# A change to a kernel

A Trainium2 kernel in Tile. Each change is traced through the code before it is run; then its result is given, and at the end why.

## The inputs

From the reference program:

~~~python
kernel_name = 'mk_conv_attn_hybrid_d4_conv_nchw96_8ba86c'
~~~

The reference program's inputs, by name, type and shape:

~~~text
x: float32 [4, 96, 64, 64]
L0_conv_ln_g: float32 [2, 96]
L0_conv_ln_b: float32 [2, 96]
L0_conv_in_w: float32 [2, 96, 384]
L0_conv_conv_w: float32 [2, 192, 4]
L0_conv_conv_b: float32 [2, 192]
L0_conv_xproj_w: float32 [2, 192, 38]
L0_conv_dt_w: float32 [2, 6, 192]
L0_conv_dt_b: float32 [2, 192]
L0_conv_A_log: float32 [2, 192, 16]
L0_conv_Dp: float32 [2, 192]
L0_conv_out_w: float32 [2, 192, 96]
L0_conv_gp_w: float32 [96, 96]
L0_conv_gp_b: float32 [96]
L0_conv_fus_w: float32 [96, 192]
L0_conv_fus_b: float32 [96]
L0_conv_bn_g: float32 [96]
L0_conv_bn_b: float32 [96]
L1_conv_conv_w: float32 [96, 1, 7, 7]
L1_conv_conv_b: float32 [96]
L1_conv_ln_g: float32 [96]
L1_conv_ln_b: float32 [96]
L1_conv_w1: float32 [96, 384]
L1_conv_b1: float32 [384]
L1_conv_w2: float32 [384, 96]
L1_conv_b2: float32 [96]
L1_conv_layer_scale: float32 [96, 1, 1]
L2_attn_Wqkv: float32 [96, 288]
L2_attn_bqkv: float32 [288]
L2_attn_Wff: float32 [96, 96]
L2_attn_bff: float32 [96]
L2_ffn_W1: float32 [384, 96]
L2_ffn_b1: float32 [384]
L2_ffn_W2: float32 [96, 384]
L2_ffn_b2: float32 [96]
L3_attn_w1: float32 [192, 96]
L3_attn_bn1_gamma: float32 [192]
L3_attn_bn1_beta: float32 [192]
L3_attn_bn1_mean: float32 [192]
L3_attn_bn1_var: float32 [192]
L3_attn_r: float32 [192, 192]
L3_attn_i: float32 [192, 192]
L3_attn_rb: float32 [192]
L3_attn_ib: float32 [192]
L3_attn_w2: float32 [96, 192]
L3_attn_bn2_gamma: float32 [96]
L3_attn_bn2_beta: float32 [96]
L3_attn_bn2_mean: float32 [96]
L3_attn_bn2_var: float32 [96]
L3_ffn_W1: float32 [384, 96]
L3_ffn_b1: float32 [384]
L3_ffn_W2: float32 [96, 384]
L3_ffn_b2: float32 [96]
~~~

## The kernel

This version passes the check below. Parts that the changes do not touch are left out, as marked.

~~~python
from contextlib import ExitStack
import numpy as np
import concourse.bass as bass
import concourse.tile as tile
from concourse import mybir
from concourse.masks import make_identity
F32 = mybir.dt.float32
F16 = mybir.dt.float16
F8 = mybir.dt.float8e5
BF16 = mybir.dt.bfloat16
AF = mybir.ActivationFunctionType
ALU = mybir.AluOpType
PSUM = bass.MemoryType.PSUM
DRAM = bass.MemoryType.DRAM
B, C, HW, L = 4, 96, 64, 4096
NT = B * L
T = 1024
NSC = L // T
MB = 512
EPS = 1e-5
DIN, NST, DTR = 192, 16, 6
HID = 384
N1, N2, NF = 128, 32, 192
# ... lines 24 to 41 left out
class Net:
# ... lines 43 to 57 left out
    def consts(self, ctx):
        tc, nc, ins = self.tc, self.nc, self.ins
        pool = ctx.enter_context(tc.tile_pool(name="const", bufs=1))
# ... lines 61 to 71 left out
        self.center = pool.tile([C, C], F32, name="center")
        nc.vector.tensor_scalar_add(self.center, self.ident[:C, :C], -1.0 / C)
        self.stats = pool.tile([C, NT // MB, 6], F32, name="stats")
        self.osc = pool.tile([C, 1], F32, name="osc")
        self.osh = pool.tile([C, 1], F32, name="osh")
    def layer0(self, dram, scratch):
        tc, nc, ins = self.tc, self.nc, self.ins
        x_in = ins["x"]
        with ExitStack() as ctx:
            cp = ctx.enter_context(tc.tile_pool(name="l0c", bufs=1))
            psum = ctx.enter_context(tc.tile_pool(name="l0p", bufs=2, space=PSUM))
            psum_x = ctx.enter_context(tc.tile_pool(name="l0x", bufs=2, space=PSUM))
            psum_y = ctx.enter_context(tc.tile_pool(name="l0y", bufs=1, space=PSUM))
# ... lines 85 to 90 left out
            def small(rows, cols):
                return psum.tile([128, MB], F32, name="w_ps", tag="ps")[:rows, :cols]
# ... lines 93 to 109 left out
            with tc.tile_pool(name="l0s", bufs=1) as wk:
# ... lines 111 to 116 left out
                rows = wk.tile([C + 1, 2 * 4 * DIN], F32, name="conv_taps")
                for a in range(0, 2 * 4 * DIN, MB):
                    ps = small(C + 1, MB)
                    nc.tensor.matmul(ps, one, row[:, a : a + MB], start=True, stop=True)
                    nc.scalar.copy(rows[:, a : a + MB], ps)
                rows = rows.rearrange("p (i k d) -> p i k d", i=2, k=4)
# ... lines 123 to 125 left out
                for i in range(2):
                    nc.vector.tensor_scalar_mul(aug[:, :C], self.ident[:C, :C], self.v(f"ln_g{i}"))
                    nc.vector.tensor_copy(aug[:, C:], self.v(f"ln_b{i}"))
                    ps = small(C + 1, HID)
                    nc.tensor.matmul(ps, aug, in_w[:, i], start=True, stop=True)
                    for k in range(4):
                        nc.vector.tensor_mul(
                            w_x[:, i, :, k, :],
                            ps[:, :DIN].rearrange("p (h c) -> p h c", h=2),
                            rows[:, i, k].rearrange("p (h c) -> p h c", h=2),
# ... lines 136 to 144 left out
                for h in range(2):
                    ps = small(C, C)
                    nc.tensor.matmul(ps, owt[:, h * C : (h + 1) * C], fus[:, 0, :], start=True, stop=True)
                    nc.vector.tensor_copy(fo[:, h, :], ps)
            wk = ctx.enter_context(tc.tile_pool(name="l0w", bufs=1))
# ... lines 150 to 158 left out
            xd = dram.tile([C, B, T], F32, name="xd")
            halves = [slice(a, a + MB) for a in range(0, T, MB)]
            AHEAD = 3
            def tile_ps(rows=C):
                return psum.tile([128, MB], F32, name="ps", tag="ps")[:rows]
# ... lines 164 to 169 left out
            def global_pool():
# ... lines 171 to 179 left out
                ps = small(C, B)
                nc.tensor.matmul(ps, gpw, pool4, start=True, stop=True)
                gp = cp.tile([C, B], F32, name="gp")
                nc.scalar.activation(gp, ps, AF.Relu, scale=1.0 / L, bias=self.v("gp_b"))
                yield
                ps = small(C, B)
# ... lines 186 to 192 left out
            def first_stage(k):
                b, s, i = items[k]
                m = made[k]
                steps = {}
                def at_slot(t):
                    def keep(f):
                        steps.setdefault(t - 24, []).append(f)
# ... lines 200 to 208 left out
                def _():
                    m["ps"] = [tile_ps(), tile_ps()]
                    for at, ps in zip(halves, m["ps"]):
                        nc.tensor.matmul(ps, self.center, m["xn"][:, at], start=True, stop=True)
                @at_slot(-5)
                def _():
                    m["sq"] = wk.tile([C, T], F32, name="sq", tag="sq")
                    for at, ps in zip(halves, m["ps"]):
                        nc.scalar.activation(m["sq"][:, at], ps, AF.Square)
                        nc.scalar.copy(n[:C, 3 + at.start : 3 + at.stop], ps)
                @at_slot(-4)
                def _():
                    m["ps"] = [tile_ps(), tile_ps()]
# ... lines 222 to 235 left out
                def conv(o, at):
# ... lines 237 to 241 left out
                    m["xc", o, at.start] = ps
                def evict(o, at):
                    nc.scalar.copy(m["xc"][:, o, at], m["xc", o, at.start])
                units = [(o, at) for o in range(2) for at in halves]
                for t, unit in enumerate(units):
                    at_slot(t - 1)(lambda unit=unit: conv(*unit))
                    if t == 0:
                        at_slot(0)(lambda: m.update(xc=wk.tile([C, 2, T], F32, name="xc", tag="xc", bufs=2)))
                    at_slot(t)(lambda unit=unit: evict(*unit))
                @at_slot(3)
                def _():
                    nc.scalar.activation(m["xc"], m["xc"], AF.Silu)
# ... lines 254 to 257 left out
                def _():
                    m["ps"] = [tile_ps(128), tile_ps(128)]
                    for at, ps in zip(halves, m["ps"]):
                        for h in range(2):
                            nc.tensor.matmul(
                                ps[:nb], xproj[:, i, h], m["xc"][:, h, at], start=h == 0, stop=h == 1
                            )
                @at_slot(7)
                def _():
                    for at, ps in zip(halves, m["ps"]):
                        nc.scalar.copy(r3[:32, at], ps[:32])
                        nc.scalar.copy(dbl[:nb, at], ps[:nb])
                    cd = m["cd"] = dram.tile([2 * NST, T], F32, name="cd", tag="cd", bufs=2)
# ... lines 271 to 274 left out
                def next_part(r):
                    rows = slice(32 * r + 32, 32 * r + 64)
                    for at, ps in zip(halves, m["ps"]):
                        nc.scalar.copy(r3[rows, at], ps[rows])
# ... lines 279 to 282 left out
                    m["ps"] = [tile_ps(), tile_ps()]
                    for at, ps in zip(halves, m["ps"]):
                        nc.tensor.matmul(ps, dtw[:, i, h * C : (h + 1) * C], dbl[:, at], start=True, stop=True)
                def dt_out(h):
                    if h == 0:
                        m["delta"] = wk.tile([C, 2, T], F32, name="delta", tag="delta")
                    for at, ps in zip(halves, m["ps"]):
                        nc.scalar.copy(m["delta"][:, h, at], ps)
# ... lines 291 to 299 left out
                    m["ps"] = [tile_ps(), tile_ps()]
# ... lines 301 to 303 left out
                def z_out(o):
                    if o == 0:
                        m["z"] = wk.tile([C, 2, T], F32, name="z", tag="z", bufs=2)
                    for at, ps in zip(halves, m["ps"]):
                        nc.scalar.copy(m["z"][:, o, at], ps)
# ... lines 309 to 313 left out
                def _():
                    m["dd"], m["ud"] = [], []
                    for h in range(2):
                        d = dram.tile([C, T], F32, name=f"dd{h}", tag=f"dd{h}", bufs=2)
                        nc.sync.dma_start(d, m["delta"][:, h])
                        m["dd"].append(d)
                def du(h):
                    u = wk.tile([C, T], F32, name="du", tag="du")
                    nc.gpsimd.tensor_mul(u, m["delta"][:, h], m["xc"][:, h])
                    d = dram.tile([C, T], F32, name=f"ud{h}", tag=f"ud{h}", bufs=2)
# ... lines 324 to 341 left out
                return steps
# ... lines 343 to 360 left out
            half = [(0, 0), (0, 1), (0, 2), (3, 0), (1, 0), (1, 1), (1, 2), (3, 1), (2, 0), (2, 1), (3, 2), (2, 2)]
            order = [(h, g, j) for h in range(2) for g, j in half]
# ... lines 363 to 370 left out
            def rep(m):
                k, t = divmod(m, NTL)
# ... lines 373 to 376 left out
            def exp(m):
                k, t = divmod(m, NTL)
# ... lines 379 to 386 left out
            def times_b(m):
                k, t = divmod(m, NTL)
# ... lines 389 to 391 left out
            def scan(m, x, u):
                k, t = divmod(m, NTL)
                b, s, i = items[k]
                h, g, j = order[t]
                if on_pool(m):
                    u = made[k].pop(("u", t))
# ... lines 398 to 402 left out
                nc.vector.tensor_tensor_scan(hs[:, 1:], made[k].pop(("da", t)), u, 0.0 if s == 0 else st, ALU.mult, ALU.add)
            def times_c(m):
                k, t = divmod(m, NTL)
                hs = made[k]["hs", t]
                nc.gpsimd.tensor_mul(hs[:, :T], hs[:, 1:], made[k]["crep", order[t][1]])
            def keep_state(m):
                k, t = divmod(m, NTL)
                b, s, i = items[k]
                col = column(t)
                if s < NSC - 1:
                    nc.scalar.copy(state[:, b, i, col : col + 1], made[k]["hs", t][:, T:])
            def start_y(k, h):
                y = made[k]["y"] = psum_y.tile([C, T], F32, name="y", tag="y")
                mm(y, dp[:, items[k][2], h], made[k]["xc"][:, h])
# ... lines 417 to 430 left out
            def project(k):
                b, s, i = items[k]
                x, z = made[k]["x"], made[k]["z"]
                for at in halves:
                    ps = made[k]["out", at.start] = tile_ps()
                    nc.tensor.matmul(ps, fus[:, 0] if i else self.ident[:C, :C], x[:, at], start=True, stop=False)
                    for h in range(2):
                        w = fo[:, h] if i else out_w[:, 0, h]
                        nc.tensor.matmul(ps, w, z[:, h, at], start=False, stop=h == 1)
            def finish(k):
                b, s, i = items[k]
                o = wk.tile([C, T], F32, name="o", tag="sq")
                a = b * L + s * T
                for at in halves:
                    ps = made[k]["out", at.start]
                    if i == 0:
                        nc.scalar.copy(o[:, at], ps)
# ... lines 448 to 454 left out
            with tc.manual_schedule(engines=engines):
# ... lines 456 to 458 left out
                for m in range(first, last + 8):
                    k, t = divmod(m, NTL)
                    if 0 <= m < last:
                        scan(m, *xu)
                    if 0 <= m + 1 < last:
                        if on_pool(m + 1):
                            exp(m + 1)
                        elif on_pool(m):
# ... lines 467 to 475 left out
                    for k0 in range(max(k - 1, 0), min(k + 1, len(items))):
                        for h0 in range(2):
                            at, o = m - 24 * k0 - 12 * h0, 12 * h0
                            if at == 4:
                                start_y(k0, h0)
# ... lines 481 to 487 left out
                            if at == 14:
                                gate(k0, h0)
                            if at == 13 and h0 == 1:
                                made[k0]["x"] = load_x(*items[k0])
                            if at == 16 and h0 == 1:
                                project(k0)
                            if at == 17 and h0 == 1:
# ... lines 495 to 506 left out
    def consts2(self, wk, small):
# ... lines 508 to 516 left out
        ps = small(128, 4)
# ... lines 518 to 533 left out
        self.ffn = {}
        for k in ("f2", "f3"):
            a = wk.tile([C, HID], F32, name="w1raw", tag="raww1")
            nc.sync.dma_start(a, ins[f"{k}_w1"])
            w1 = pool.tile([C, HID], F8, name=f"{k}w1q")
            nc.vector.tensor_copy(w1, a, saturate=False)
            a = wk.tile([128, 3, C], F32, name="w2raw", tag="raww2")
            nc.sync.dma_start(a, ins[f"{k}_w2"])
            w2 = pool.tile([128, 3, C], F8, name=f"{k}w2q")
            nc.vector.tensor_copy(w2, a, saturate=False)
            b1 = pool.tile([128, 3], F32, name=f"{k}b1q")
            b2 = pool.tile([C, 1], F32, name=f"{k}b2q")
            for b, src in ((b1, self.v128(f"{k}_b1", 0, 3)), (b2, self.v(f"{k}_b2"))):
                q = wk.tile(list(b.shape), F8, name="bq", tag=f"bq{b.shape[0]}{k}")
                nc.vector.tensor_copy(q, src, saturate=False)
                nc.vector.tensor_copy(b, q)
            self.ffn[k] = (w1, w2, b1, b2)
        self.a_w1 = load("a_w1", [C + 1, NF])
        rows = wk.tile([C + 1, 4, NF], F32, name="bn1_rows")
        nc.sync.dma_start(rows, ins["bn1_rows"].partition_broadcast(C + 1))
        s1 = wk.tile([C + 1, NF], F32, name="bn1_s")
        nc.scalar.activation(s1, rows[:, 3, :], AF.Sqrt, bias=self.eps[: C + 1])
        nc.vector.reciprocal(s1, s1)
        nc.vector.tensor_mul(s1, s1, rows[:, 0, :])
        nc.vector.tensor_mul(self.a_w1[:C], self.a_w1[:C], s1[:C])
        shift = wk.tile([C + 1, NF], F32, name="bn1_b")
        nc.vector.tensor_mul(shift, s1, rows[:, 2, :])
        nc.vector.tensor_sub(self.a_w1[C:], rows[C:, 1, :], shift[C:])
# ... lines 562 to 564 left out
        self.b2 = pool.tile([C, 1], F32, name="bn2_b")
        nc.vector.tensor_mul(self.b2, self.s2, self.v("m2"))
        nc.vector.tensor_sub(self.b2, self.v("be2"), self.b2)
# ... lines 568 to 572 left out
        for half in range(2):
            ps = small(C, C)
            nc.tensor.matmul(ps, raw[:, half * C : (half + 1) * C], gain, start=True, stop=True)
            nc.vector.tensor_copy(self.a_w2[:, half], ps)
        self.dft1 = load("dft1", [N1, 2 * 65])
# ... lines 578 to 580 left out
    def layer1(self, scratch, t):
        tc, nc, ins = self.tc, self.nc, self.ins
        NR = L // 128
        GC = 4
        engines = {mybir.EngineType.PE, mybir.EngineType.DVE, mybir.EngineType.Activation, mybir.EngineType.Pool}
        with ExitStack() as ctx:
            xpool = ctx.enter_context(tc.tile_pool(name="l1x", bufs=1))
            xt = xpool.tile([128, C, B, NR + 4], F32, name="xt")
            cb = xpool.tile([C, 1], F32, name="cb")
            with (
                tc.manual_schedule(engines=engines),
                tc.tile_pool(name="l1a", bufs=1) as wk,
                tc.tile_pool(name="l1ap", bufs=1, space=PSUM) as psum,
            ):
                for at in (slice(0, 2), slice(NR + 2, NR + 4)):
                    nc.gpsimd.memset(xt[:, :, :, at], 0.0)
                def tokens(b, s):
                    at = slice(b * L + s * T, b * L + (s + 1) * T)
# ... lines 599 to 604 left out
                def turn(b, s):
                    for h in range(2):
                        ps = psum.tile([128, 4, C], F32, name="xt_ps", tag="xt", bufs=4)
                        for d in range(4):
                            a = b * L + s * T + (4 * h + d) * 128
# ... lines 610 to 614 left out
                        else:
                            nc.scalar.copy(dst, ps)
# ... lines 617 to 622 left out
                ps = psum.tile([128, 4, C], F32, name="cb_ps", tag="xt", bufs=4)[:C, 0, :1]
                nc.tensor.matmul(ps, self.center, self.v("c_b"), start=True, stop=True)
# ... lines 625 to 635 left out
                def small(rows, cols):
                    ps = psum.tile([128, 4, C], F32, name="w_ps", tag="xt", bufs=4)
                    return ps.rearrange("p a c -> p (a c)")[:rows, :cols]
                x2 = [outer(0)]
                for g in range(C // GC):
                    if g == 8:
                        self.consts2(wk, small)
# ... lines 643 to 645 left out
                    ps = psum.tile([128, GC, B, NR], F32, name="cv_ps", tag="cv", bufs=4)
# ... lines 647 to 656 left out
                    else:
                        nc.scalar.copy(dst, ps)
            wk = ctx.enter_context(tc.tile_pool(name="l1w", bufs=1))
            psum = ctx.enter_context(tc.tile_pool(name="l1p", bufs=1, space=PSUM))
            acc, sq, xc, g = {}, {}, {}, {}
            def back(i):
                ps = psum.tile([C, 4, 128], F32, name="tp_ps", tag="tp")
                b, r = divmod(4 * i, NR)
# ... lines 665 to 668 left out
            def centered(i):
                ps = psum.tile([C, MB], F32, name="xc_ps", tag="ln", bufs=2)
                nc.tensor.matmul(ps, self.center, acc.pop(i), start=True, stop=True)
                sq[i] = wk.tile([C, MB], F32, name="sq", tag="sq", bufs=6)
                nc.scalar.activation(sq[i], ps, AF.Square, bias=cb)
                xc[i] = wk.tile([C, MB], F32, name="xc", tag="xc", bufs=9)
                nc.vector.tensor_scalar_add(xc[i], ps, cb)
            def normed(i):
                ps = psum.tile([C, MB], F32, name="v_ps", tag="ln", bufs=2)
                nc.tensor.matmul(ps, self.ones, sq.pop(i), start=True, stop=True)
                rs = wk.tile([C, MB], F32, name="rs", tag="rs", bufs=3)
                nc.scalar.activation(rs, ps, AF.Ln, scale=1.0 / C, bias=self.eps[:C])
                nc.scalar.activation(rs, rs, AF.Exp, scale=-0.5)
                nc.gpsimd.tensor_mul(xc[i], xc[i], rs)
            def hidden(i):
                g[i] = wk.tile([128, 3, MB], F32, name="g", tag="g", bufs=3)
                n = xc.pop(i)
                for m in range(3):
                    ps = psum.tile([128, MB], F32, name="g_ps", tag="g", bufs=4)
                    nc.tensor.matmul(ps, self.c_w1[:, m * 128 : (m + 1) * 128], n, start=True, stop=True)
                    nc.scalar.activation(g[i][:, m, :], ps, AF.Gelu, bias=self.c_b1[:, m : m + 1])
            def out(i):
                ps = psum.tile([C, MB], F32, name="m_ps", tag="m")
                for m in range(3):
                    nc.tensor.matmul(ps, self.c_w2[:, m, :], g[i][:, m, :], start=m == 0, stop=m == 2)
                g.pop(i)
                td = t[:, i * MB : (i + 1) * MB]
                nc.vector.scalar_tensor_tensor(td, ps, self.c_b2, td, ALU.add, ALU.add)
            n = NT // MB
            with tc.manual_schedule(engines=engines):
                for i in range(4):
                    back(i)
                    if i:
                        centered(i - 1)
                centered(3)
                for i in range(0, n, 4):
                    nc.scalar.preload_act_table_set(ACT_EXP_LN)
                    more = i + 4 < n
                    for d in range(4):
                        normed(i + d)
                        if more:
                            back(i + 4 + d)
                    hidden(i)
                    for d in range(4):
                        if more:
                            centered(i + 4 + d)
                        if d < 3:
                            hidden(i + d + 1)
                        out(i + d)
    def norm_steps(self, t, wk, psum):
# ... lines 719 to 726 stand in the diff
            ps = psum.tile([C, MB], F32, name="v_ps", tag="v")
            nc.tensor.matmul(ps, self.ones, sq.pop(i), start=True, stop=True)
            r = rs[i] = wk.tile([C, MB], F32, name="rs", tag="rs", bufs=3)
            nc.scalar.activation(r, ps, AF.Ln, scale=1.0 / C, bias=self.eps[:C])
            nc.scalar.activation(r, r, AF.Exp, scale=-0.5)
# ... lines 732 to 748 stand in the diff
                nc.gpsimd.memset(h[C:], 1.0)
                hs.append(h)
            ht, gram, g = {}, {}, {}
            def block(i):
                b, s = divmod(i, NB)
                return hs[b % 2][:, s * MB : (s + 1) * MB]
            def turn(i):
                h = block(i)
                ps = psum.tile([128, 4, C + 1], F32, name="ht_ps", tag="ht")
                for d in range(4):
                    nc.tensor.matmul(
                        ps[:, d], h[:, d * 128 : (d + 1) * 128], self.ident[: C + 1, : C + 1], start=True, stop=True
                    )
                ht[i] = wk.tile([128, 4, C + 1], F32, name="ht", tag="hts", bufs=2)
                nc.scalar.copy(ht[i], ps)
            def products(i):
                b, s = divmod(i, NB)
                if s == 0:
                    gram[b] = psum.tile([C + 1, C + 1], F32, name="gram", tag="gram")
                h = ht.pop(i)
                for d in range(4):
                    nc.tensor.matmul(
                        gram[b], h[:, d], h[:, d], start=s == 0 and d == 0, stop=s == NB - 1 and d == 3
                    )
# ... lines 773 to 779 stand in the diff
                def one():
                    m["g"] = wk.tile([C + 1, C + 1], F32, name="grams", tag="grams")
                    nc.scalar.copy(m["g"], gram.pop(b))
                def two():
                    m["p"], ps = small(m["g"], self.wkv[:, :C], C + 1, "gk")
                    nc.scalar.copy(m["p"], ps)
                def three():
                    m["m"], ps = small(self.wkv[:, C:], m["p"], C, "kv")
                    nc.vector.tensor_mul(m["m"], ps, self.mask)
                def four():
                    m["w"], ps = small(m["m"], self.wff, C, "mw")
                    nc.scalar.copy(m["w"], ps)
                def five():
                    g[b], ps = small(self.wqt, m["w"], C + 1, "g")
                    nc.scalar.copy(g[b], ps)
                return [one, two, three, four, five]
            def out(i):
                ps = psum.tile([C, MB], F32, name="o_ps", tag="o")
# ... lines 798 to 812 stand in the diff
                        steps = weights((j - 4) // NB)
                else:
                    for f in steps[:1]:
                        f()
                    steps = steps[1:]
                if 0 <= j - 3 < n:
                    turn(j - 3)
# ... lines 820 to 830 stand in the diff
            wk = ctx.enter_context(tc.tile_pool(name=f"{k}w", bufs=2))
            psum = ctx.enter_context(tc.tile_pool(name=f"{k}p", bufs=1, space=PSUM))
# ... lines 833 to 882 stand in the diff
        units = [(b, half) for b in range(B) for half in range(2)]
        its = [(u, g) for u in range(len(units)) for g in range(0, CG, G)]
        with ExitStack() as ctx:
# ... lines 886 to 893 stand in the diff
            def misc(rows):
                return pln.tile([128, MB], F32, name="m_ps", tag="m", bufs=2)[:rows]
            def norm1(b, a, kept):
                ps = misc(C)
                x = t[:, b * L + a : b * L + a + MB]
                nc.tensor.matmul(ps, self.ones, x, start=True, stop=True)
                nc.vector.scalar_tensor_tensor(h[:C, a : a + MB], ps, -1.0 / C, x, ALU.mult, ALU.add)
                kept[a] = wk.tile([C, MB], F32, name="ln_sq", tag="sq", bufs=2)
                nc.scalar.activation(kept[a], h[:C, a : a + MB], AF.Square)
# ... lines 903 to 909 stand in the diff
            def norm(b):
                kept = {}
                steps = [lambda a=a: norm1(b, a, kept) for a in range(0, L, MB)]
                steps2 = [lambda a=a: norm2(a, kept) for a in range(0, L, MB)]
                order = steps[:1]
# ... lines 915 to 934 stand in the diff
                for d in range(G):
                    a = d % 3 * 2 * K1
                    nc.tensor.matmul(ps[:, d // 3, a : a + 2 * K1], hh[u][:, g + d], self.dft1, start=True, stop=True)
                pp = []
                for k in range(2):
                    p = wk.tile([128, G, 2, K1], F32, name=f"p{k}", tag=f"p{k}")
                    nc.vector.tensor_mul(
                        p.rearrange("p (a g) r k -> p a g (r k)", a=2),
                        ps[:, :, : 6 * K1].rearrange("p a (g k) -> p a g k", g=3),
                        self.twid[:, k : k + 1, None, :].to_broadcast([128, 2, 3, 2 * K1]),
                    )
                    pp.append(p)
                f[i] = wk.tile([128, 2, G, K1], F32, name="f", tag="f", bufs=2)
                for r in range(2):
                    nc.gpsimd.tensor_add(f[i][:, r], pp[0][:, :, r, :], pp[1][:, :, 1 - r, :])
            def over_n2(i):
                u, g = its[i]
                cg = units[u][1] * CG + g
                fr, fi = (f[i][:, r].rearrange("p g k -> p (g k)") for r in range(2))
                f.pop(i)
                xr, xi = (pln.tile([128, MB], F32, name=f"x{r}_ps", tag=f"x{r}")[:, : G * K1] for r in "ri")
                nc.tensor.matmul(xi, bc, fi, start=True, stop=False)
                nc.tensor.matmul(xi, nbs, fr, start=False, stop=True)
                nc.tensor.matmul(xr, bc, fr, start=True, stop=False)
                nc.tensor.matmul(xr, bs, fi, start=False, stop=True)
                ec = wk.tile([128, 2, G, K1], F32, name="ec", tag="ec")
                coef = self.v128("id", 0, 96).rearrange("p (k g) -> p k g", k=2)[:, :, cg : cg + G]
                nc.vector.tensor_mul(
                    ec,
                    xi.rearrange("p (o g k) -> p o g k", o=1, g=G).to_broadcast([128, 2, G, K1]),
                    coef[:, :, :, None].to_broadcast([128, 2, G, K1]),
                )
                v = av[i] = wk.tile([128, 4, G, K1], F32, name="av", tag="av", bufs=2)
                for d in range(G):
                    at = slice(d * K1, (d + 1) * K1)
                    for k, (w, bias) in enumerate((("rd", "rb"), ("id", "ib"))):
                        nc.scalar.activation(
                            v[:, k, d], xr[:, at], AF.Identity, scale=self.v128(w, cg + d), bias=self.v128(bias, cg + d)
                        )
                nc.gpsimd.tensor_add(v[:, 2:4], v[:, 0:2], ec)
                nc.gpsimd.tensor_sub(v[:, 0:2], v[:, 0:2], ec)
            def fold(i):
                u, g = its[i]
                v = av.pop(i)
                nc.scalar.activation(v[:, 1:3], v[:, 1:3], AF.Relu)
                z = zz[i] = wk.tile([128, G, 3, K1 - 1], F32, name="zz", tag="zz", bufs=2)
                if g == 0:
                    z64[u] = wk.tile([128, 2, CG], F32, name="z64", tag="z64", bufs=2)
                for k, (one, two, op) in enumerate(((0, 2, ALU.add), (3, 1, ALU.subtract))):
                    nc.vector.scalar_tensor_tensor(
                        z[:, :, 1 + k], v[:, one, :, : K1 - 1], 0.0, v[:, two, :, : K1 - 1], ALU.max, op
                    )
                    nc.vector.scalar_tensor_tensor(
                        z64[u][:, k, g : g + G], v[:, one, :, K1 - 1], 0.0, v[:, two, :, K1 - 1], ALU.max, op
                    )
                nc.scalar.mul(z[:, :, 0], z[:, :, 2], -1.0)
            def over_k2(i):
                u, g = its[i]
                z = zz.pop(i)
                if g == 0:
                    bt[u] = wk.tile([N1, N2, C], F32, name="bt", tag="bt", bufs=2)
                for e in range(0, G, 3):
                    ps = pln.tile([N1, 3, 128], F32, name="i1_ps", tag="i1", bufs=2)
                    for d in range(3):
                        zd = z[:, e + d].rearrange("p k m -> p (k m)")
                        nc.tensor.matmul(ps[:, d], zd[:, 64:], bc, start=True, stop=False)
                        nc.tensor.matmul(ps[:, d], zd[:, :128], bs, start=False, stop=True)
                    nc.scalar.copy(
                        bt[u].rearrange("p n (g c) -> p g n c", c=4)[:, g + e : g + e + 3],
                        ps.rearrange("p g (n c) -> p g n c", c=4),
                    )
            def row64(u):
                ps = misc(CG)[:, :128]
                for k in range(2):
                    nc.tensor.matmul(ps, z64[u][:, k], self.dft64[:, k], start=k == 0, stop=k == 1)
                r = wk.tile([CG, N2, 4], F32, name="r64", tag="r64", bufs=2)
                nc.scalar.copy(r, ps.rearrange("p (n c) -> p n c", c=4))
                d = dram.tile([1, N2 * C], F32, name="d64", tag="d64", bufs=2)
# ... lines 1013 to 1019 stand in the diff
                    nc.tensor.matmul(ps[:, d], bt[u][:, n + d], gt[:, d], start=True, stop=True)
                kept[u, n] = wk.tile([C, MB], F32, name="ys", tag="ys", bufs=2)
                nc.scalar.copy(kept[u, n], ps.rearrange("p n a -> p (n a)"))
            def w2(u, n, kept):
                b, half = units[u]
                ps = misc(C)
                nc.tensor.matmul(ps, self.a_w2[:, half, :], kept.pop((u, n)), start=True, stop=True)
                ps = ps.rearrange("p (n a) -> p n a", n=4)
                td = ft[b][:, n : n + 4]
                if half == 0:
                    nc.vector.scalar_tensor_tensor(td, ps, self.b2, td, ALU.add, ALU.add)
                else:
# ... lines 1032 to 1040 stand in the diff
                    main, fill = [], []
                    ub, k = divmod(j - 2 * PER, PER)
                    if j < len(its):
                        main.append(lambda j=j: over_n1(j))
                    blocks = [(ub, n) for n in (8 * k, 8 * k + 4)] if 0 <= ub < len(units) else []
                    if 2 <= j < len(its) + 2:
                        main.append(lambda j=j: fold(j - 2))
                    if blocks:
                        main.append(lambda: over_k1(*blocks[0], kept))
                    if 1 <= j < len(its) + 1:
                        main.append(lambda j=j: over_n2(j - 1))
                    if blocks:
                        main.append(lambda: (w2(*blocks[0], kept), over_k1(*blocks[1], kept)))
                    if 3 <= j < len(its) + 3:
                        main.append(lambda j=j: over_k2(j - 3))
                    if blocks:
                        main.append(lambda: w2(*blocks[1], kept))
# ... lines 1058 to 1071 stand in the diff
                        take = -(-len(fill) // left)
                        for f1 in fill[:take]:
                            f1()
                        fill, left = fill[take:], left - 1
def build(tc, ins, out):
    net = Net(tc, ins, out)
    with ExitStack() as ctx:
        dram = ctx.enter_context(tc.tile_pool(name="dram", bufs=1, space=DRAM))
        scratch = dram.tile([C, NT], F32, name="scratch")
        net.consts(ctx)
        net.layer0(dram, scratch)
        net.pool2 = ctx.enter_context(tc.tile_pool(name="const2", bufs=1))
# ... lines 1084 to 1092 stand in the diff
def _constants():
    f32 = np.float32
    p, k = np.arange(128), np.arange(C)
    sel_b = np.stack([(k[:, None] % 32 == 4 * g + p[None] // 32) for g in range(4)], 1)
    sel_r = (p[:, None] % 32 == p[None, :32]).astype(f32)
    part = np.zeros((C, 2, C))
    for r in range(2):
        for q in range(r + 1, 3):
            part[32 * r : 32 * r + 32, r, 32 * q : 32 * q + 32] = -np.eye(32)
    mask = ((k[:, None] // 16 == k[None] // 16) * 0.25).astype(f32)
    a, k1 = np.arange(N1), np.arange(65)
    th = 2 * np.pi * np.outer(a, k1) / N1
    dft1 = np.concatenate([np.cos(th), -np.sin(th)], 1) / 64
    th = 2 * np.pi * np.outer(np.repeat(np.arange(N2), 4), k1) / L
    tre, tim = np.cos(th), -np.sin(th)
    twid = np.stack([np.concatenate([tre, tre], 1), np.concatenate([tim, -tim], 1)], 1)
    m = np.arange(N2)
    th = 2 * np.pi * np.outer(m, m) / N2
    eye = np.eye(4)
    bc, bs = np.kron(np.cos(th), eye), np.kron(np.sin(th), eye)
    dft2 = np.concatenate([-bs, bc, bs], 1)
    th = np.pi * np.outer(2 * m + 1, m) / N2
    dft64 = np.stack([np.kron(np.cos(th), eye), np.kron(-np.sin(th), eye)], 1)
    k1 = np.arange(64)
    tok = 32 * a[None] + m[:, None]
    th = 2 * np.pi * (k1[:, None, None] * tok[None] % L) / L
    idft = np.concatenate([np.cos(th), -np.sin(th)], 0) / 64
    idft[64] = (1 - 2 * (a % 2)) / 64
    idft[[0, 64]] /= 2
    return {
        "sel_b": sel_b.astype(f32),
        "part": part.astype(f32),
        "sel_r": sel_r,
        "mask": mask,
        "dft1": dft1.astype(f32),
        "twid": twid.astype(f32),
        "dft2": dft2.astype(f32),
        "dft64": dft64.astype(f32),
        "idft": idft.astype(f32),
    }
def _bands(w):
    y, x = np.meshgrid(np.arange(2), np.arange(HW), indexing="ij")
    y, x = y.reshape(-1), x.reshape(-1)
    dx = x[:, None] - x[None] + 3
    bands = np.zeros((C, 4, 128, 128), np.float32)
    for k, pairs in enumerate(((-1,), (0,), (1,), (-2, 2))):
        for j in pairs:
            dy = 2 * j + y[:, None] - y[None] + 3
# ... lines 1141 to 1143 left out
def _lay_out(i):
# ... lines 1145 to 1155 left out
    v96 |= {"c_b": c["conv_b"], "c_ln_g": c["ln_g"], "c_ln_b": c["ln_b"], "c_b2": c["b2"], "c_ls": c["layer_scale"]}
# ... lines 1157 to 1161 left out
    for k, v in (("c_b1", c["b1"]), ("f2_b1", f["L2_ffn_b1"]), ("f3_b1", f["L3_ffn_b1"])):
# ... lines 1163 to 1171 left out
    arrays = {
        "x": f["x"].reshape(B, C, L),
# ... lines 1174 to 1185 left out
        "c_w1": c["w1"],
        "c_w2": c["w2"].reshape(3, 128, C).transpose(1, 0, 2),
# ... lines 1188 to 1192 left out
        "a_w1": np.concatenate([a["w1"].T, np.zeros((1, NF), np.float32)], 0),
        "a_w2": a["w2"],
    }
    for k in ("f2", "f3"):
        w = f"L{k[1]}_ffn_"
# ... lines 1198 to 1201 left out
def kernel(**inputs):
# ... lines 1203 to 1210 left out
    out = nc.dram_tensor("out", (B, C, L), F32, kind="ExternalOutput").ap()
# ... lines 1212 to 1215 left out
~~~

## The check

Each version is built for the chip and then run in the instruction-level simulator with its race detector on. The run must end, and the outputs must be finite and agree with the reference within bounds. A version can fail by a data race, a semaphore race, a deadlock, NaN or inf, wrong values, a read of memory that it has not written, or a refusal by the build. The simulator fills memory that was never written with NaN and refuses most reads of bytes that still belong to an earlier tile. Tile gives a tile its slot at its first write; tiles of one tag take their slots in the order in which the code first writes them, while other ready work may be reordered; a deadlock over slots is found when the kernel is built. The race detector takes semaphore waits and drains, with what follows from them, as order. Queue order serves between TensorE's matmuls and transposes, except in the row-tile case below; on another engine it does not order a compute instruction's write after an earlier compute instruction's read, whatever the distance. It also counts as data races, when nothing orders them, two engines on one PSUM bank and 32-partition quadrant, reads included; two matmuls from different row tiles of one tiling mode into one bank and quadrant; and two Pool instructions in which different Q7 cores both read or both write the same 16 partitions, the cores being counted from each operand's start partition. A wait on an engine's compute instruction covers its earlier compute instructions. Most reads of SBUF or PSUM bytes last written under another tensor's name are refused, padding included.

## Change 1, to the kernel above

~~~diff
--- before.py
+++ after.py
@@ -719,8 +719,9 @@
         nc = self.nc
         xc, sq, rs = {}, {}, {}
         def center(i):
+            a = i * MB % NT
             xc[i] = psum.tile([C, MB], F32, name="xc_ps", tag="xc", bufs=3)
-            nc.tensor.matmul(xc[i], self.center, t[:, i * MB : (i + 1) * MB], start=True, stop=True)
+            nc.tensor.matmul(xc[i], self.center, t[:, a : a + MB], start=True, stop=True)
             sq[i] = wk.tile([C, MB], F32, name="sq", tag="sq", bufs=3)
             nc.scalar.activation(sq[i], xc[i], AF.Square)
         def scale(i):
@@ -732,17 +733,19 @@
         def norm(i, out, **kw):
             nc.vector.tensor_mul(out, xc.pop(i), rs.pop(i), **kw)
         return center, scale, norm
-    def attention(self, t):
+    def layer2(self, t, h3):
         tc, nc = self.tc, self.nc
         NB = L // MB
         n = B * NB
         engines = {mybir.EngineType.PE, mybir.EngineType.DVE, mybir.EngineType.Activation, mybir.EngineType.Pool}
         with ExitStack() as ctx:
-            wk = ctx.enter_context(tc.tile_pool(name="atw", bufs=1))
-            psum = ctx.enter_context(tc.tile_pool(name="atp", bufs=1, space=PSUM))
+            wk = ctx.enter_context(tc.tile_pool(name="l2w", bufs=1))
+            psum = ctx.enter_context(tc.tile_pool(name="l2p", bufs=1, space=PSUM))
             tc.keep_in_program_order(nc.scalar.preload_act_table_set(ACT_EXP_LN))
             ctx.enter_context(tc.manual_schedule(engines=engines))
             center, scale, norm = self.norm_steps(t, wk, psum)
+            hidden, project, xq = self.ffn_steps("f2", t, wk, psum, ("ht", "gram", "small", "o"))
+            nc.gpsimd.memset(h3[C:], 1.0)
             hs = []
             for k in range(2):
                 h = wk.tile([C + 1, L], F32, name=f"h{k}")
@@ -773,7 +776,7 @@
             def small(w, x, rows, name):
                 ps = psum.tile([C + 1, C], F32, name="small_ps", tag="small")[:rows]
                 nc.tensor.matmul(ps, w, x, start=True, stop=True)
-                r = wk.tile([C + 1, C], F32, name=name, tag=name)[:rows]
+                r = wk.tile([C + 1, C], F32, name=name, tag=name, bufs=2)[:rows]
                 return r, ps
             def weights(b):
                 m = {}
@@ -798,15 +801,20 @@
                 nc.tensor.matmul(ps, g[i // NB], block(i), start=True, stop=True)
                 td = t[:, i * MB : (i + 1) * MB]
                 nc.vector.scalar_tensor_tensor(td, ps, self.v("bff"), td, ALU.add, ALU.add)
-            lag = NB + 4
+            lag = NB + 3
             steps = []
-            for j in range(n + lag + 4):
-                if 0 <= j - 1 < n:
+            for j in range(2 * n + NB + 2):
+                if 0 <= j - 1 < 2 * n + NB:
                     scale(j - 1)
-                if j < n:
+                if j < 2 * n + NB:
                     center(j)
-                if 0 <= j - 2 < n:
-                    norm(j - 2, block(j - 2)[:C])
+                i = j - 2
+                if 0 <= i < n:
+                    norm(i, block(i)[:C])
+                elif n <= i < 2 * n:
+                    norm(i, xq(i - n), saturate=False)
+                elif i >= 2 * n:
+                    norm(i, h3[:C, (i - 2 * n) * MB : (i - 2 * n + 1) * MB])
                 if 0 <= j - 4 < n:
                     products(j - 4)
                     if (j - 4) % NB == NB - 1:
@@ -820,11 +828,47 @@
                 for f in steps[:2]:
                     f()
                 steps = steps[2:]
-                if 0 <= j - 4 - lag + 1 < n:
-                    out(j - 4 - lag + 1)
-    def qffn(self, t, k, out=None):
+                if 0 <= j - 4 - lag < n:
+                    out(j - 4 - lag)
+                if 0 <= j - n - 5 < n:
+                    project(j - n - 5)
+                if 0 <= j - n - 3 < n:
+                    hidden(j - n - 3)
+    def ffn_steps(self, k, t, wk, psum, tags, out=None):
+        nc = self.nc
+        w1, w2, b1, b2 = self.ffn[k]
+        x, hq = {}, {}
+        def xq(i):
+            x[i] = wk.tile([C, MB], F8, name="xq", tag="xq", bufs=2)
+            return x[i]
+        def hidden(i):
+            xi = x.pop(i)
+            q = hq[i] = wk.tile([128, 3, MB], F8, name="hq", tag="hq", bufs=3)
+            for m in range(3):
+                ps = psum.tile([128, MB], F32, name="h_ps", tag=tags[m])
+                nc.tensor.matmul(ps, w1[:, m * 128 : (m + 1) * 128], xi, start=True, stop=True)
+                y = wk.tile([128, MB], F16, name="y", tag="y", bufs=4)
+                nc.scalar.copy(y, ps)
+                y2 = wk.tile([128, MB], F16, name="y2", tag="y2", bufs=4)
+                nc.vector.tensor_scalar(y2, y, b1[:, m : m + 1], 0.0, ALU.add, ALU.max)
+                nc.gpsimd.tensor_copy(q[:, m, :], y2, saturate=False)
+        def project(i):
+            ps = psum.tile([C, MB], F32, name="y_ps", tag=tags[3])
+            q = hq.pop(i)
+            for m in range(3):
+                nc.tensor.matmul(ps, w2[:, m, :], q[:, m], start=m == 0, stop=m == 2)
+            z = wk.tile([C, MB], F16, name="z", tag="z", bufs=2)
+            nc.vector.tensor_copy(z, ps)
+            z2 = wk.tile([C, MB], F16, name="z2", tag="z2", bufs=2)
+            nc.vector.tensor_scalar_add(z2, z, b2)
+            td = t[:, i * MB : (i + 1) * MB]
+            nc.gpsimd.tensor_add(td, td, z2)
+            if out is not None:
+                b, s = divmod(i, L // MB)
+                nc.sync.dma_start(out[b, :, s * MB : (s + 1) * MB], td)
+        return hidden, project, xq
+    def qffn(self, t, k, out):
         tc, nc = self.tc, self.nc
-        w1, w2, b1, b2 = self.ffn[k]
         n = NT // MB
         engines = {mybir.EngineType.PE, mybir.EngineType.DVE, mybir.EngineType.Activation, mybir.EngineType.Pool}
         with ExitStack() as ctx:
@@ -833,50 +877,19 @@
             tc.keep_in_program_order(nc.scalar.preload_act_table_set(ACT_EXP_LN))
             ctx.enter_context(tc.manual_schedule(engines=engines))
             center, scale, norm = self.norm_steps(t, wk, psum)
-            xq, hq = {}, {}
-            def normed(i):
-                xq[i] = wk.tile([C, MB], F8, name="xq", tag="xq")
-                norm(i, xq[i], saturate=False)
-            def hidden(i):
-                x = xq.pop(i)
-                q = hq[i] = wk.tile([128, 3, MB], F8, name="hq", tag="hq")
-                for m in range(3):
-                    ps = psum.tile([128, MB], F32, name="h_ps", tag="h", bufs=3)
-                    nc.tensor.matmul(ps, w1[:, m * 128 : (m + 1) * 128], x, start=True, stop=True)
-                    y = wk.tile([128, MB], F16, name="y", tag="y", bufs=4)
-                    if m < 2:
-                        nc.scalar.copy(y, ps)
-                    else:
-                        nc.vector.tensor_copy(y, ps)
-                    y2 = wk.tile([128, MB], F16, name="y2", tag="y2", bufs=4)
-                    nc.vector.tensor_scalar(y2, y, b1[:, m : m + 1], 0.0, ALU.add, ALU.max)
-                    nc.gpsimd.tensor_copy(q[:, m, :], y2, saturate=False)
-            def project(i):
-                ps = psum.tile([C, MB], F32, name="y_ps", tag="y")
-                q = hq.pop(i)
-                for m in range(3):
-                    nc.tensor.matmul(ps, w2[:, m, :], q[:, m], start=m == 0, stop=m == 2)
-                z = wk.tile([C, MB], F16, name="z", tag="z")
-                nc.vector.tensor_copy(z, ps)
-                z2 = wk.tile([C, MB], F16, name="z2", tag="z2")
-                nc.vector.tensor_scalar_add(z2, z, b2)
-                td = t[:, i * MB : (i + 1) * MB]
-                nc.gpsimd.tensor_add(td, td, z2)
-                if out is not None:
-                    b, s = divmod(i, L // MB)
-                    nc.sync.dma_start(out[b, :, s * MB : (s + 1) * MB], td)
-            for j in range(n + 4):
+            hidden, project, xq = self.ffn_steps(k, t, wk, psum, ("h0", "h1", "h2", "y"), out)
+            for j in range(n + 5):
                 if 0 <= j - 1 < n:
                     scale(j - 1)
                 if j < n:
                     center(j)
                 if 0 <= j - 2 < n:
-                    normed(j - 2)
-                if 0 <= j - 4 < n:
-                    project(j - 4)
+                    norm(j - 2, xq(j - 2), saturate=False)
+                if 0 <= j - 5 < n:
+                    project(j - 5)
                 if 0 <= j - 3 < n:
                     hidden(j - 3)
-    def fourier(self, dram, t):
+    def fourier(self, dram, t, h):
         tc, nc, ins = self.tc, self.nc, self.ins
         CG, G, K1 = 24, 6, 65
         PER = CG // G
@@ -886,8 +899,6 @@
             wk = ctx.enter_context(tc.tile_pool(name="fw", bufs=1))
             pln = ctx.enter_context(tc.tile_pool(name="fp", bufs=1, space=PSUM))
             self.tc.keep_in_program_order(nc.scalar.preload_act_table_set(ACT_EXP_LN))
-            h = wk.tile([C + 1, L], F32, name="h")
-            nc.gpsimd.memset(h[C:], 1.0)
             nbs, bc, bs = (self.dft2[:, k * 128 : (k + 1) * 128] for k in range(3))
             hh, bt, z64, f, x, av, zz = {}, {}, {}, {}, {}, {}, {}
             ft = [t[:, b * L : (b + 1) * L].rearrange("p (a n) -> p n a", n=N2) for b in range(B)]
@@ -903,7 +914,7 @@
             def norm2(a, kept):
                 ps = misc(C)
                 nc.tensor.matmul(ps, self.ones, kept.pop(a), start=True, stop=True)
-                rs = wk.tile([C, MB], F32, name="ln_rs", tag="rs", bufs=2)
+                rs = wk.tile([C, MB], F32, name="ln_rs", tag="rs")
                 nc.scalar.activation(rs, ps, AF.Ln, scale=1.0 / C, bias=self.eps[:C])
                 nc.scalar.activation(rs, rs, AF.Exp, scale=-0.5)
                 nc.gpsimd.tensor_mul(h[:C, a : a + MB], h[:C, a : a + MB], rs)
@@ -915,20 +926,19 @@
                 for one, two in zip(steps[1:], steps2):
                     order += [one, two]
                 return order + steps2[-1:]
-            def w1(u, n):
+            def w1(b, n):
                 if n == 0:
-                    hh[u] = wk.tile([N1, CG, N2, 4], F32, name="hh", tag="hh", bufs=2)
-                half = units[u][1]
-                ps = misc(N1)[:, : 4 * C].rearrange("p (n c) -> p n c", n=4)
-                for d in range(4):
-                    nc.tensor.matmul(
-                        ps[:, d, :], h[:, n + d :: N2], self.a_w1[:, half * C : (half + 1) * C], start=True, stop=True
+                    for half in range(2):
+                        hh[2 * b + half] = wk.tile([N1, CG, N2, 4], F32, name="hh", tag="hh", bufs=3)
+                ps = misc(N1)[:, : 4 * C].rearrange("p (n c) -> p n c", n=2)
+                for d in range(2):
+                    nc.tensor.matmul(ps[:, d, :], h[:, n + d :: N2], self.a_w1, start=True, stop=True)
+                for half in range(2):
+                    nc.scalar.activation(
+                        hh[2 * b + half][:, :, n : n + 2, :].rearrange("p g n c -> p n g c"),
+                        ps[:, :, half * C : (half + 1) * C].rearrange("p n (g c) -> p n g c", c=4),
+                        AF.Relu,
                     )
-                nc.scalar.activation(
-                    hh[u][:, :, n : n + 4, :].rearrange("p g n c -> p n g c"),
-                    ps.rearrange("p n (g c) -> p n g c", c=4),
-                    AF.Relu,
-                )
             def over_n1(i):
                 u, g = its[i]
                 ps = pln.tile([128, 2, MB], F32, name="s1_ps", tag="s1")
@@ -1013,7 +1023,7 @@
                 nc.sync.dma_start(d.rearrange("o (n g c) -> g (o n) c", n=N2, c=4), r)
                 nc.sync.dma_start(bt[u][64:65].rearrange("p n c -> p (n c)"), d)
             def over_k1(u, n, kept):
-                gt = wk.tile([N1, 4, N1], F32, name="gt", tag="gt", bufs=3)
+                gt = wk.tile([N1, 4, N1], F32, name="gt", tag="gt", bufs=2)
                 nc.sync.dma_start(gt, ins["idft"][:, n : n + 4])
                 ps = misc(C).rearrange("p (n a) -> p n a", n=4)
                 for d in range(4):
@@ -1032,9 +1042,7 @@
                     nc.vector.tensor_add(td, td, ps)
             engines = {mybir.EngineType.PE, mybir.EngineType.DVE, mybir.EngineType.Activation, mybir.EngineType.Pool}
             with tc.manual_schedule(engines=engines):
-                for f0 in norm(0):
-                    f0()
-                for n in range(0, N2, 4):
+                for n in range(0, N2, 2):
                     w1(0, n)
                 kept = {}
                 for j in range(len(its) + 12):
@@ -1058,14 +1066,13 @@
                     u, k = divmod(j, PER)
                     if (j - 7) % PER == 0 and 0 <= (j - 7) // PER < len(units):
                         fill.append(lambda j=j: row64((j - 7) // PER))
-                    if u + 1 < len(units):
+                    if u + 2 < len(units):
+                        b = u // 2 + 1
                         if u % 2 == 0:
-                            fill += [lambda n=n: w1(u + 1, n) for n in (8 * k, 8 * k + 4)]
-                        elif k < 3:
-                            steps = norm(units[u + 1][0]) if k == 0 else steps
-                            fill += steps[6 * k : 6 * k + 6]
+                            steps = norm(b) if k == 0 else steps
+                            fill += steps[4 * k : 4 * k + 4]
                         else:
-                            fill += [lambda n=n: w1(u + 1, n) for n in range(0, N2, 4)]
+                            fill += [lambda b=b, n=n: w1(b, n) for n in range(8 * k, 8 * k + 8, 2)]
                     left = len(main)
                     for f0 in main:
                         f0()
@@ -1084,9 +1091,10 @@
         tp = ctx.enter_context(tc.tile_pool(name="t", bufs=1))
         t = tp.tile([C, NT], F32, name="t")
         net.layer1(scratch, t)
-        net.attention(t)
-        net.qffn(t, "f2")
-        net.fourier(dram, t)
+        with tc.tile_pool(name="h3", bufs=1) as hp:
+            h = hp.tile([C + 1, L], F32, name="h")
+            net.layer2(t, h)
+            net.fourier(dram, t, h)
         net.qffn(t, "f3", out)
 def _halves(a):
     return np.ascontiguousarray(np.moveaxis(a.reshape(2, C, *a.shape[1:]), 0, 1))
~~~

### Trace

1. The hunks in order:
   - `center`: reads `t` at `i * MB % NT`.
   - `attention` becomes `layer2(t, h3)`: pools `l2w`/`l2p`, FFN steps on PSUM tags `ht`, `gram`, `small`, `o`, and a memset of `h3[C:]`.
   - `small`: SBUF tags get `bufs=2`.
   - Main loop: 2n+NB+2 trips, `lag` 11, and three destinations for `norm`.
   - `ffn_steps`: factored out, tags `xq` 2, `hq` 3, `y` and `y2` 4, `z` and `z2` 2; all three first evictions on ScalarE.
   - `qffn`: tags `h0,h1,h2,y`, `project` one trip later.
   - `fourier`: takes `h`; `rs` 2→1, `hh` 2→3, `gt` 3→2; `w1(b, n)` does both halves with two tokens per partition; the prologue `norm(0)` is removed and the fill is rescheduled.
   - `build`: a pool `h3` around both layers.

2. Indices of the layer2 loop, with n=32 and NB=8, so 74 trips.
   - Is `t` final where it is read? `out(i)` runs at j=i+15. The FFN's `center(32+i)` runs at j=32+i, 17 trips later.
   - `project(i)` runs at j=37+i. The third pass `center(64+s)`, s=0..7, runs at j=64+s and wraps to a=512s, whose `project(s)` ran by j=44.
   - The last `project(31)` falls at j=68 and the last norm at j=73 (i=71, columns 3584:4096 of `h3`).
   - Every consumer follows its producer in program order, and the `t` slices are tracked by Tile.

3. Does `hs[b % 2]` get overwritten too early? `norm(16+s)` writes batch 0's buffer at j=18+s; `out(s)` read it at j=15+s. The old offset was 4+12-1=15 and the new one is 4+11=15, so the lag is unchanged. For batch 3, weights start at j=35 (`one`, `two`) and the remaining three run at j=36, before `out(24)` at j=39. For middle batches `five` runs at 8b+13. With two `g` slots, `g[b+1]` at 8b+21 need not displace `g[b]`, which is read until 8b+22. Closed.

4. PSUM in layer2. `xc` 3 + `v` 1 + `ht`, `gram`, `small`, `o` = 8 banks.
   - Is `gram[3]` still live when `hidden(0)` takes tag `gram`? At j=35 `products(31)` comes first, then `one()` copies `gram.pop(3)`, then `hidden(0)` writes m=1. Its release precedes the new writer in program order.
   - `turn(31)` was at j=34, so `ht` is free.
   - `two()` at j=35 evicts `small` before m=2; `three` at j=36 follows the ScalarE copy of that `h_ps`.
   - Tag `o` alternates between `out` and `project` from j=37 to 46; both evictions are on VectorE in the order of their matmuls.
   - Every release depends on instructions earlier in program order, so in-order queues cannot form a cycle. `h_ps` is written over all 128 partitions and 512 columns before it is read, and `y_ps` over its 96.

5. FFN slots. `xq(i)` is written at j=34+i and read by `hidden(i)` at 35+i, after `xq(i+1)` is written: two live, two slots. `hq(i)` is written at 35+i and read by `project(i)` at 37+i, which stands before `hidden(i+2)`: at most two live of three slots. In `qffn` the same spacing holds; `project(31)` is at j=36, the last trip of n+5=37. Banks there are 3+1+3+1=8.

6. Operands. `norm` multiplies one PSUM input by one SBUF input on VectorE, within the Trainium skill's limit of one PSUM tensor input on that engine (PSUM page). The Pool instructions touch only SBUF. ScalarE copies PSUM into SBUF F16 `y`, so the narrow-write rule for PSUM does not arise. `self.ffn` is filled by `consts2` in layer1, before layer2.

7. Who writes `h` before `w1(0, n)`? Row 96 comes from `nc.gpsimd.memset(h3[C:], 1.0)`; rows 0:96, all 4096 columns, come from the third pass. Its arithmetic is (I−1/C)x times exp(−0.5·ln(var+eps)), the same as `norm1`/`norm2`. Same tile and name, in a pool that outlives layer2. `t` of batch 0 has had its f2 update by then. Closed.

8. New `w1`. `misc(N1)[:, :384]` as n=2, c=192; each matmul writes 192 columns from `a_w1` [97,192]. Both use `start=True` in one bank, but nothing accumulates later, so cleared bits do no harm. The activation reads [128,2,24,4] at `half*96` and writes `hh` as [128,2,24,4]. n over 0,2,..,30 covers 32 tokens per partition.

9. Schedule of the fill. For u=0, `norm(1)` gives 16 steps, four per k; all of `w1(0)` was issued before. For u=1 (j=4..7) `w1(1, n)` has n in 8k..8k+6. `norm(2)` at j=8..11 overwrites `h` after that; u=4 and 5 prepare batch 3, and unit 6 starts at j=24. The bound u+2<8 matches. `w2` starts on batch 0 at j=8, so it does not touch batch 1 or later before their norms.

10. `hh` slots. At j=4, `hh[2]` and `hh[3]` are first written while `hh[1]` is in use; `hh[0]` was last read by `over_n1(3)`. Three live, three slots. At j=12 `hh[4]`, `hh[5]` take those of `hh[1]`, `hh[2]` (last read at j=11) while `hh[3]` is live. It closes exactly.

11. `rs` at one slot: the next `Ln` waits for the previous Pool multiply, earlier in program order. `gt` at two slots: the third block's load waits for the first block's matmuls, which need only instructions earlier in program order. Less overlap, no cycle.

12. Space in fourier. Growth is `hh` +12288, `gt` −2048, `rs` −2048: 8192 bytes net. Printed tiles with `t` and `h`: 65536+16384+36864+24576+384+6240+6240+3120+12480+9216+4096+2048+4096+4096+1024 = 196400. Against the skill's roughly 208 KiB usable, 16592 remain for the two constant pools, whose lines are partly left out; the printed members are each about 1.5 KiB or less. The total cannot be formed, and nothing printed exceeds it. Layer2 is far smaller.

13. Weighing: no fault follows. The riskiest access is the first write of `hh[2]`/`hh[3]` at j=4, closed by `bufs=3` and the end of `over_n1(3)`; the next is tag `gram`, closed by `one()` preceding `hidden(0)` at j=35. The remaining doubt is unprinted constant space. The version is expected to pass.

Verdict before the run: it passes the check (chance of passing: 88 in 100).

### Result

The version passed the check. It also gave the right result on a Trainium2 chip.

## Why change 1 passed

A near version deadlocked:

~~~text
DeadlockException: Deadlock detected!
Tile g_18132 (needed by I-18133, InstTensorCopy from kernel.py::797) is waiting for a slot of tag 'g' (without tag= or offset=, a tile's tag is its name) of pool 'l2w' (bufs=1); all of that tag's slots are held by g_17939.
Tile h_ps_18152 (needed by I-18153, InstMatmult from kernel.py::849) is waiting for a slot of tag 'small' of pool 'l2p' (bufs=1); all of that tag's slots are held by small_ps_18130.
If the tiles on a line above must be live at the same time, raise bufs= for their tag or give some of them another tag.
  line 1220, in kernel: with tile.TileContext(nc) as tc:
~~~

From that version to this one:

~~~diff
--- before.py
+++ after.py
@@ -777,5 +777,5 @@
                 ps = psum.tile([C + 1, C], F32, name="small_ps", tag="small")[:rows]
                 nc.tensor.matmul(ps, w, x, start=True, stop=True)
-                r = wk.tile([C + 1, C], F32, name=name, tag=name)[:rows]
+                r = wk.tile([C + 1, C], F32, name=name, tag=name, bufs=2)[:rows]
                 return r, ps
             def weights(b):
~~~

The place that could break is tag `g` of pool `l2w`. With n=32, `five` writes `g[3]` in trip 36, while `out(22)` and `out(23)` read `g[2]` in trips 37 and 38. The line `r = wk.tile([C + 1, C], F32, name=name, tag=name, bufs=2)[:rows]` lets `g[3]` take the slot of `g[1]`, last read by `out(15)` in trip 30.

The near version lacks only that `bufs=2`. Its message names `g_18132` waiting for `g_17939`, and `h_ps_18152` waiting for tag `small`, held by `small_ps_18130`. From the code these are `g[3]`, `g[2]`, the m=2 matmul of `hidden(1)` in trip 36, and the PSUM tile that `five` copies. The cycle follows: the copy needs `g[2]` released after `out(23)`; that matmul stands on TensorE behind `h_ps`; `h_ps` needs `small`, released by the copy.

The earlier kernel had one `g` slot and the same offset of 15, but no `hidden` stood before `out(23)`, so TensorE could reach it. At trip 21 `g[1]` would wait for `out(7)` in trip 22; nothing printed before that matmul needs the stalled copy.

The deciding rule is slots granted at first write, which comes from the check, and here released after the last reader, which is inferred from the held slots in the message.

The trace in hindsight. Step 3 came nearest: "With two g slots, g[b+1] at 8b+21 need not displace g[b]" names the reserve that holds, but only with the timing of the middle batches. For batch 3, `five` runs in trip 36, two trips before `out(23)` in 38. Step 4 followed tag `small` for `hidden(0)` and concluded "in-order queues cannot form a cycle", which is right with two `g` slots but was not joined to step 3: the cycle through `hidden(1)` was never traced. Step 13 called the first write of `hh[2]`/`hh[3]` the riskiest. The result settles the doubt about constant space that step 12 left to partly unprinted lines.

To carry over. When new work joins a pipelined loop and shares a PSUM tag with an old stage, trace whether that stage's evicting copy waits for an SBUF slot whose last reader stands behind the new matmul on TensorE, and do so for the last batch as well as a middle one.
